# A change to a kernel

A Trainium2 kernel in Tile. Each change is traced through the code before it is run; then its result is given, and at the end why.

## The inputs

From the reference program:

~~~python
kernel_name = 'mk_adaln_attn_ffn_d1_seqx_r4_ac83b5'
~~~

The reference program's inputs, by name, type and shape:

~~~text
x: float32 [2, 1024, 256]
cond_8: float32 [2, 8]
L0_cond_W_base: float32 [256, 256]
L0_cond_b_base: float32 [256]
L0_cond_As: float32 [8, 16, 256]
L0_cond_Bs: float32 [8, 256, 16]
L0_attn_in_proj_w: float32 [1024, 256]
L0_attn_out_proj_w: float32 [256, 512]
L0_attn_conv_w_f: float32 [512, 4]
L0_attn_conv_b_f: float32 [512]
L0_attn_x_proj_w_f: float32 [48, 512]
L0_attn_dt_proj_w_f: float32 [512, 16]
L0_attn_dt_proj_b_f: float32 [512]
L0_attn_A_log_f: float32 [512, 16]
L0_attn_D_f: float32 [512]
L0_attn_conv_w_r: float32 [512, 4]
L0_attn_conv_b_r: float32 [512]
L0_attn_x_proj_w_r: float32 [48, 512]
L0_attn_dt_proj_w_r: float32 [512, 16]
L0_attn_dt_proj_b_r: float32 [512]
L0_attn_A_log_r: float32 [512, 16]
L0_attn_D_r: float32 [512]
L0_cond2_weight: float32 [8, 256, 256]
L0_cond2_mask: float32 [256, 256]
L0_cond2_bias: float32 [256]
L0_ffn_Wg: float32 [256, 8]
L0_ffn_bg: float32 [8]
L0_ffn_W1: float32 [8, 256, 1024]
L0_ffn_W2: float32 [8, 1024, 256]
L0_ffn_W3: float32 [8, 256, 1024]
~~~

## The kernel

This version passes the check below. Parts that the changes do not touch are left out, as marked.

~~~python
from contextlib import ExitStack
from functools import partial
import concourse.bass as bass
import concourse.tile as tile
from concourse import mybir
from concourse.bass import ds, ts
from concourse.masks import make_identity, make_upper_triangular
from concourse._compat import with_exitstack
F32 = mybir.dt.float32
BF16 = mybir.dt.bfloat16
I32 = mybir.dt.int32
AF = mybir.ActivationFunctionType
ALU = mybir.AluOpType
AX = mybir.AxisListType
PSUM = bass.MemoryType.PSUM
P = 128
B, L, DM = 2, 1024, 256
NT = B * L
DI, NS, DTR, DC = 512, 16, 16, 4
NE, HF = 8, 1024
TC = 512
KD = DM // P
KI = DI // P
KH = HF // P
NCH = L // TC
PADX = DC - 1
QW = 32
NI = P // QW
NG = NS // NI
NQ = DI // QW
LORA_SCALE = 2.0
# ... lines 32 to 35 left out
WBUFS = 3
ROW_B, ROW_C, ROW_DT, XROWS = 0, 32, 64, 80
# ... lines 38 to 61 left out
):
    nc = tc.nc
    const = ctx.enter_context(tc.tile_pool(name="const", bufs=1))
    ident = const.tile([P, P], F32, name="ident")
    make_identity(nc, ident)
    xT = const.tile([P, KD, NT], F32, name="xT")
    xT_src = xT_in.rearrange("(k p) t -> p k t", p=P)
    wbotT = const.tile([P, B, KD, DM], F32, name="wbotT")
    c2_bias_sb = const.tile([P, KD], F32, name="c2_bias_sb")
    moe_dram = ctx.enter_context(tc.tile_pool(name="moe_dram", bufs=1, space=bass.MemoryType.DRAM))
    yrows = moe_dram.tile([NT + P, DM], F32, name="yrows")
    xrows = moe_dram.tile([NT + P, DM], F32, name="xrows")
    xrows0 = moe_dram.tile([L, DM], F32, name="xrows0")
    in_eff = const.tile([P, B, KD, 2 * DI], F32, name="in_eff")
    xp = const.tile([P, KI, L + 2 * PADX], F32, name="xp")
    wg_sb = const.tile([P, KD, NE], F32, name="wg_sb")
    bg_sb = const.tile([P, NE], F32, name="bg_sb")
    logits = const.tile([P, NTT, NE], F32, name="logits")
    consumed = const.tile([P, NE], F32, name="consumed")
    eid = const.tile([P, WBUFS + NBLK], F32, name="eid")
    ctl = const.tile([P, 2, NBLK], I32, name="ctl")
    pair = ctx.enter_context(tc.tile_pool(name="pair", bufs=2))
    small = ctx.enter_context(tc.tile_pool(name="small", bufs=2))
    mamba = ExitStack()
# ... lines 86 to 91 stand in the diff
            dict(
                conv_w=mconst.tile([P, KI, DC], F32, name=f"conv_w_{tag}"),
                conv_b=mconst.tile([P, KI], F32, name=f"conv_b_{tag}"),
                xprojT=mconst.tile([P, KI, XROWS], F32, name=f"xprojT_{tag}"),
                dtprojT=mconst.tile([XROWS, DI], F32, name=f"dtprojT_{tag}"),
                dt_b=mconst.tile([P, KI], F32, name=f"dt_b_{tag}"),
                a=mconst.tile([P, NQ, NG], F32, name=f"a_{tag}"),
                d=mconst.tile([P, KI], F32, name=f"d_{tag}"),
# ... lines 100 to 123 stand in the diff
        for k in range(DC):
# ... lines 125 to 235 stand in the diff
        ident[0:NS, 0:NS]
        .rearrange("n (i s) -> n i s", s=NG)
# ... lines 238 to 268 stand in the diff
                ps, in_eff[:, b, k, ts(m, P)], xT[:, k, cols], start=(k == 0), stop=(k == KD - 1)
            )
    def step(product, act=(), hold=1, vector=(), pool=(), then=()):
        return dict(
            product=product,
            act=list(act),
            hold=hold,
            vector=list(vector),
            pool=list(pool),
            then=list(then),
            ready=lambda: True,
        )
    def step_in(b, c, m):
        box = {}
        def product():
            box["ps"] = bank(f"px_{b}_{c}_{m}")
            project(box["ps"], b, m, ds(b * L + c * TC, TC))
        def evict():
            nc.scalar.activation(
                xp[:, m, ds(PADX + c * TC, TC)],
                box["ps"],
                AF.Identity,
                bias=in_bias[:, m : m + 1],
            )
        return step(product, [evict])
    szs = {}
    def step_gate(i, m):
        b, rev, c = order[i]
        box = {}
        def product():
            if m == 0:
                szs[i] = pair.tile([P, KI, TC], F32, tag="sz", name=f"sz_{i}")
            box["ps"] = bank(f"pz_{i}_{m}")
            project(box["ps"], b, KI + m, ds(b * L + c * TC, TC))
        def evict():
            nc.scalar.activation(
                szs[i][:, m, :], box["ps"], AF.Identity, bias=in_bias[:, KI + m : KI + m + 1]
# ... lines 306 to 312 stand in the diff
        blk = blocks[i] = {}
        blk["xc"] = xc = pair.tile([P, KI, TC], F32, tag="xc", name=f"xc_{nm}")
        out = []
        def conv(d):
            box = {}
            def product():
                box["ps"] = bank(f"pcv_{nm}_{d}")
                for k in range(DC):
                    off = c * TC + (2 * PADX - k if rev else k)
                    nc.tensor.matmul(
                        box["ps"],
                        cdiag[:, d, k, :],
                        xp[:, d, ds(off, TC)],
                        start=(k == 0),
# ... lines 327 to 344 stand in the diff
                box["e"] = small.tile([P, TC], F32, tag=tag, name=f"silu_{tag}_{nm}")
                nc.scalar.activation(box["e"], v, AF.Exp, scale=-1.0)
            def act2():
                nc.scalar.activation(box["e"], box["e"], AF.Ln, bias=1.0)
            def act3():
                nc.scalar.activation(box["e"], box["e"], AF.Exp, scale=-1.0)
            def multiply():
                nc.gpsimd.tensor_tensor(v, v, box["e"], ALU.mult)
                blk["gated"] = blk.get("gated", 0) + counts
            return [act1, act2, act3], multiply
        def also(st, acts, multiply):
            st.setdefault("also", []).append(step(None, acts, pool=[multiply]))
        def x_proj():
# ... lines 358 to 370 stand in the diff
                nc.scalar.copy(blk["xdbl"], box["ps"][0:XROWS, :])
            def write_c():
                blk["crow"] = dram.tile([NI, NG * TC], F32, tag="crow", name=f"crow_{nm}")
                nc.sync.dma_start(
                    blk["crow"].rearrange("i (s t) -> (i s) t", s=NG),
# ... lines 376 to 381 stand in the diff
                    blk["c4"][:, s, :],
# ... lines 383 to 392 stand in the diff
                nc.tensor.matmul(
                    box["ps"],
                    w["dtprojT"][ROW_DT : ROW_DT + DTR, ts(d, P)],
                    blk["xdbl"][ROW_DT : ROW_DT + DTR, :],
                    start=True,
                    stop=True,
                )
# ... lines 400 to 409 stand in the diff
                nc.scalar.activation(tile_("ev"), box["ps"], AF.Abs, bias=bias)
            def act1():
                nc.scalar.activation(box["ev"], box["ev"], AF.Exp, scale=-1.0)
            def act2():
                nc.scalar.activation(tile_("u"), box["ev"], AF.Identity, bias=1.0)
            def act3():
                nc.scalar.activation(tile_("av"), box["u"], AF.Ln)
# ... lines 417 to 443 stand in the diff
                out[d]["act"] += acts
                out[d]["pool"].append(multiply)
                if rev and d in (1, 2):
                    also(out[d], *silu(szs[i][:, d - 1, :], tags[d - 1]))
            out[-1]["hold"] = len(out[-1]["act"])
        if i + 1 < nblk and order[i + 1][1] != rev:
            out[-1]["pool"] += [partial(conv_diagonals, 1 - rev, d) for d in range(KI)]
        out.append(x_proj())
# ... lines 452 to 458 stand in the diff
        box = {}
        def product():
            assert (i, KI - 1) in taken
            box["ps"] = bank(f"po_{i}_{m}")
            for k in range(KI):
                nc.tensor.matmul(
                    box["ps"],
                    out_projT_sb[:, k, ts(m, P)],
                    ysums[c][:, k, :],
                    start=(k == 0),
                    stop=(k == KI - 1),
                )
        def evict():
            x_m = xT[:, m, ds(b * L + c * TC, TC)]
            nc.vector.tensor_tensor(x_m, x_m, box["ps"], ALU.add)
        return step(product, hold=0, vector=[evict])
    taken = set()
    states, ysums, hbs, spreads, das, quads = {}, {}, {}, {}, {}, {}
    def broadcast_b(i):
        b4 = blocks[i]["b4"] = ps_b.tile([P, NG, TC], F32, tag="b4", name=f"b4_{i}")
        for s in range(NG):
            nc.tensor.matmul(
                b4[:, s, :],
                sel[:, s].rearrange("n i c -> n (i c)"),
                blocks[i]["xdbl"][ROW_B : ROW_B + NS, :],
                start=True,
                stop=True,
            )
    def spread(j):
        i, g = divmod(j, NQ)
        rows = blocks[i]["rows"]
        assert blocks[i].get("written", 0) > g // NI, (i, g)
        out = []
        for w, tag in enumerate(("dt4", "dtx4")):
            t = ring.tile([P, TC], F32, tag=tag, name=f"{tag}_{j}")
            nc.sync.dma_start(
                t, rows[w, ts(g, QW), :].unsqueeze(0).to_broadcast([NI, QW, TC])
            )
            out.append(t)
        spreads[j] = out
    def decay(j, s):
        if j >= total:
            return
        i, g = divmod(j, NQ)
        da = das[j, s] = ps_a.tile([P, TC], F32, tag="da", name=f"da_{j}_{s}")
        a = dirs[order[i][1]]["a"]
        nc.scalar.activation(da, spreads[j][0], AF.Exp, scale=a[:, g, s : s + 1])
    def inject(j):
        i, g = divmod(j, NQ)
        b, rev, c = order[i]
        if i % NCH == 0 and g == 0:
            states[b, rev] = small.tile([P, NQ, NG], F32, tag="state", name=f"state_{i}")
        hb = hbs[j] = hpool.tile([P, NG, TC], F32, tag="hb", name=f"hb_{j}")
# ... lines 512 to 522 left out
    def scan(j, s):
        i, g = divmod(j, NQ)
        b, rev, c = order[i]
        turned = -1 if rev else 1
        h_s = hbs[j][:, s, ::turned]
        nc.vector.tensor_tensor_scan(
            h_s,
            das.pop((j, s))[:, ::turned],
            h_s,
            0.0 if i % NCH == 0 else states[b, rev][:, g, s : s + 1],
            ALU.mult,
            ALU.add,
        )
    def readout(j):
        i, g = divmod(j, NQ)
        b, rev, c = order[i]
# ... lines 539 to 544 stand in the diff
        for s in range(NG):
            eng = nc.vector if s == NG - 1 else nc.gpsimd
            eng.tensor_tensor(hb[:, s, :], hb[:, s, :], blocks[i]["c4"][:, s, :], ALU.mult)
    def add_states(group):
        i, g = divmod(group[0], NQ)
        b, rev, c = order[i]
        d = g // NI
        w, xc = dirs[rev], blocks[i]["xc"]
        if g % NI == 0:
            yp = quads[i] = ps_y.tile([P, TC], F32, tag="yp", name=f"yp_{i}_{d}")
            nc.tensor.matmul(
                yp, w["ddiag"][:, d, :], xc[:, d, :], start=True, stop=False, skip_group_check=True
# ... lines 557 to 561 left out
        yp = quads[i]
# ... lines 563 to 576 left out
    def take(i, d):
        b, rev, c = order[i]
        if not rev and d == 0:
            ysums[c] = pair.tile([P, KI, TC], F32, tag="ysum", name=f"ysum_{i}")
        yp, ysum = quads[i], ysums[c]
# ... lines 582 to 587 left out
    def last_out(m, ks):
        if m not in outs:
            if m == 0:
                outs[m] = ps_m.tile([P, TC], F32, tag="mm", name="po_last_0")
            else:
                b_left.append(ps_b.tile([P, NG, TC], F32, tag="b4", name="b_left"))
# ... lines 594 to 604 left out
    NQC = TC // P
# ... lines 606 to 665 left out
        start, evict = banked([P, NQC, NE], logits_product, partial(logits_evict, t=t), f"plog_{t}")
        out.append(step(start, hold=0, vector=[evict]))
# ... lines 668 to 751 left out
        rest = f32(n2)
# ... lines 753 to 780 left out
        box = {}
# ... lines 782 to 847 left out
        own = tiles(f32(n2 * NE), i=2, t=nt, e=NE)
        at, over, off = f32(n2), f32(n2), f32(n2)
# ... lines 850 to 870 left out
        after = tiles(f32(nb * NE), k=nb, e=NE)
        AB = [P, nb, NE]
        cols = ds(WBUFS + j0, nb)
# ... lines 874 to 936 left out
        index = index_of[ph] = const.tile([P, nb], I32, name=f"index_{ph}")
# ... lines 938 to 989 left out
    def load_weights(j):
        if j < WBUFS:
            wbufs.append(
                (
                    pair.tile([P, KD, HF], F32, tag="sz", name=f"w1_{j}"),
                    pair.tile([P, KD, HF], F32, tag="xc", name=f"w3_{j}"),
                    pair.tile([P, KH, DM], F32, tag="c4", name=f"w2_{j}"),
                )
            )
        e = nc.sync.value_load(ctl[0:1, 0, j : j + 1], min_val=0, max_val=NE - 1)
        how = {}
        if j >= WBUFS:
            how["cond"] = nc.sync.value_load(ctl[0:1, 1, j : j + 1], min_val=0, max_val=1)
        w1_sb, w3_sb, w2_sb = wbufs[j % WBUFS]
# ... lines 1004 to 1027 stand in the diff
        first = [step_in(0, 1, m) for m in range(KI)] if i == 0 else []
        out = [step_out(i - 1, m) for m in range(KD)] if i and order[i - 1][1] else []
        between = []
        if i + 1 in new:
            between += [step_in(b + 1, 1, m) for m in range(KI)]
        if i + 2 in new:
            between += [step_in(b + 1, 0, m) for m in range(KI)]
        if i + 2 < nblk and order[i + 2][1]:
# ... lines 1036 to 1038 left out
        *conv, x_proj, d0, d1, d2, d3 = steps_prepare(i + 1)
        assert len(conv) == KI
        deltas = [d0, d1, d2, d3]
        tail = []
        if i + 3 == nblk:
            tail = t01[:2]
        elif i + 2 == nblk:
            between, tail = t01[2:] + t00[:1], t00[1:2]
        rest = [x_proj]
        for st in deltas:
            rest += [st, between.pop(0) if between else None]
        return first + conv[:2] + out + conv[2:] + rest + between + tail
# ... lines 1051 to 1060 stand in the diff
            small.tile([P, TC], F32, tag=tag, name=f"route_{tag}") for tag in ("dt", "ev", "u")
        ]
        free = [0] * len(slots)
        def f32(n):
            k = next(k for k in range(len(slots)) if free[k] + n <= TC)
            free[k] += n
            return slots[k][:, free[k] - n : free[k]]
        half = small.tile([P, 2 * TC], BF16, tag="av", name="route_av")
        used = [0]
        def bf16(n):
            used[0] += n
            assert used[0] <= 2 * TC
            return half[:, used[0] - n : used[0]]
        hoff = [
            small.tile([P, NT0, P], BF16, tag=tag, name=f"hoff_0_{tag}") for tag in ("dt", "ev")
# ... lines 1076 to 1078 left out
        halves = small.tile([P, 2, DM], F32, tag="av", name="zeros")
# ... lines 1080 to 1091 left out
        def f():
            for k in keys:
                for g in r0[k]:
                    g()
# ... lines 1096 to 1105 left out
    beside(last_block, 5, sp=[zero_spare])
    beside(last_block, 0, act=[route_first])
    beside(last_block, 1, vector=run("first"))
    beside(last_block, 2, vector=run("second"))
    beside(last_block, 3, vector=run("picked", "cum"))
    beside(last_block, 4, act=run("exp"))
    beside(last_block, 5, pool=run("denominator"))
    beside(last_block, 6, vector=run("inverse", "counts", "ends"))
    beside(last_block, 7, vector=run("places"), pool=run("gates"))
    beside(last_block, 8, vector=run("blocks"))
    beside(last_block, 9, vector=run("experts"), pool=run("hot_0"))
    beside(last_block, 10, pool=run("hot_1", "values"))
    beside(last_block, 13, pool=run("index") + [lambda: gather(0, r0["xg"][:, 0, :])])
    beside(last_block, 14, pool=[lambda: gather(1, r0["xg"][:, 1, :])])
# ... lines 1120 to 1136 stand in the diff
    def begin(st):
        nonlocal held
        st["product"]()
        held = st["hold"] + len(st["vector"])
        for one in [st, *st.get("also", ())]:
            for k, f in enumerate(one["act"]):
                frees = one is st and k < st["hold"]
                act_q.append((f, frees, one if k == len(one["act"]) - 1 else None))
        vec_q.extend(st["vector"])
    def after_act(j, st):
        if st["pool"]:
            pool_q.extend((f, st if k == len(st["pool"]) - 1 else None) for k, f in enumerate(st["pool"]))
        else:
            after_pool(j, st)
    def after_pool(j, st):
        for k, f in enumerate(st["then"]):
            if f:
                sp_q.setdefault(j + (1 if st["pool"] else 1 + k), []).append(f)
    def next_act(j):
        nonlocal held
        f, frees, st = act_q.pop(0)
        f()
# ... lines 1159 to 1181 stand in the diff
        injects.pop(0)()
        if ("act", j) in takes:
# ... lines 1184 to 1190 stand in the diff
            broadcast_b(i + 1)
        if steps and (not steps[0] or not held and steps[0]["ready"]()):
# ... lines 1193 to 1198 stand in the diff
            if g0 % NI == NI - 2:
                rev0 = order[i0][1]
                takes["vec" if rev0 else "act", j + 1 if rev0 else j + 2] = partial(
                    take, i0, g0 // NI
                )
        if j + KD >= total:
            last_out(j + KD - total, range(KI - 1))
        for s in range(NG):
            scan(j, s)
# ... lines 1208 to 1215 stand in the diff
            elif s == NG - 2:
                for f in more["vector"]:
                    f()
# ... lines 1219 to 1225 stand in the diff
        for f in more["pool"]:
            f()
        readout(j)
        pin(mark)
    assert not (steps or act_q or pool_q or vec_q or sp_q or extra or takes)
    NH = HF // TC
    def hidden(j, n, xs, pa, pb, h):
        w1_sb, w3_sb, _ = wbufs[j % WBUFS]
        for w_sb, ps in ((w1_sb, pa), (w3_sb, pb)):
            for k in range(KD):
                nc.tensor.matmul(
                    ps, xs[:, k, :], w_sb[:, k, ts(n, TC)], start=(k == 0), stop=(k == KD - 1)
# ... lines 1238 to 1240 left out
    mark = len(traced)
# ... lines 1242 to 1245 left out
    pt = b_left[0][:, 0, 0:DM].rearrange("p (k t) -> p k t", k=KD)
# ... lines 1247 to 1261 left out
    moe = ctx.enter_context(tc.tile_pool(name="moe", bufs=1, **own))
    ps_ab = ctx.enter_context(tc.tile_pool(name="ps_ab", bufs=2, space=PSUM, **own))
    ps_t = ctx.enter_context(tc.tile_pool(name="ps_t", bufs=2, space=PSUM, **own))
    ps_o = ctx.enter_context(tc.tile_pool(name="ps_o", bufs=2, space=PSUM, **own))
    def scale(j):
# ... lines 1267 to 1269 left out
    def turn(j):
        xg = coming.pop(j)
        pt = ps_t.tile([P, KD, P], F32, tag="t", name=f"pxs_{j}")
# ... lines 1273 to 1283 left out
    def turn_hidden(j, h):
        hT = work.tile([P, KH, P], F32, tag="hT", name=f"hT_{j}")
        per = TC // P
        for n in range(NH):
            pt = ps_t.tile([P, per, P], F32, tag="t", name=f"phT_{j}_{n}")
            for k in range(per):
                nc.tensor.transpose(pt[:, k, :], h[n][:, ts(k, P)], ident)
            copy = nc.scalar.copy if n % 2 == 0 else nc.vector.tensor_copy
# ... lines 1292 to 1315 left out
        made.append(moe.tile([P, n], dtype, name=f"route_{len(made)}"))
# ... lines 1317 to 1343 left out
    mark = len(traced)
    for j in range(2, GATHERS):
        fetch(j)
    xs, before = r0["xs"], None
# ... lines 1348 to 1382 left out
        before = h
    second_layer(NBLK - 1, turn_hidden(NBLK - 1, before))
    pin(mark)
    yrs = [pair.tile([P, L // P, DM], F32, tag="ysum", name=f"yr_{b}") for b in range(B)]
# ... lines 1387 to 1417 left out
        xp = a[f"L0_attn_x_proj_w_{s}"]
# ... lines 1419 to 1460 left out
~~~

## The check

Each version is built for the chip and then run in the instruction-level simulator with its race detector on. The run must end, and the outputs must be finite and agree with the reference within bounds. A version can fail by a data race, a semaphore race, a deadlock, NaN or inf, wrong values, a read of memory that it has not written, or a refusal by the build. The simulator fills memory that was never written with NaN and refuses most reads of bytes that still belong to an earlier tile. Tile gives a tile its slot at its first write; tiles of one tag take their slots in the order in which the code first writes them, while other ready work may be reordered; a deadlock over slots is found when the kernel is built.

## Change 1, to the kernel above

~~~diff
--- before.py
+++ after.py
@@ -86,6 +86,8 @@
     dram = mamba.enter_context(tc.tile_pool(name="dram", bufs=2, space=bass.MemoryType.DRAM))
     mconst = mamba.enter_context(tc.tile_pool(name="mconst", bufs=1))
     in_bias = mconst.tile([P, 2 * KI], F32, name="in_bias")
+    out_projT_sb = mconst.tile([P, KI, DM], F32, name="out_projT_sb")
+    fold = mconst.tile([P, QW], F32, name="fold")
     dirs = []
     for tag, (conv_w, conv_b, xprojT, dtprojT, dt_b, a_log, d_skip) in (("f", dir_f), ("r", dir_r)):
         dirs.append(
@@ -100,24 +102,27 @@
                 ddiag=mconst.tile([P, KI, P], F32, name=f"ddiag_{tag}"),
             )
         )
-    def load_dir(rev):
+    def load_dir(rev, eng):
         conv_w, conv_b, xprojT, dtprojT, dt_b, a_log, d_skip = (dir_f, dir_r)[rev]
         w = dirs[rev]
-        nc.scalar.dma_start(w["conv_w"], conv_w.rearrange("(k p) c -> p k c", p=P))
-        nc.scalar.dma_start(w["conv_b"], conv_b)
-        nc.scalar.dma_start(w["xprojT"], xprojT.rearrange("(k p) m -> p k m", p=P))
-        nc.scalar.dma_start(w["dtprojT"][ROW_DT : ROW_DT + DTR, :], dtprojT)
-        nc.scalar.dma_start(w["dt_b"], dt_b)
+        eng.dma_start(w["conv_w"], conv_w.rearrange("(k p) c -> p k c", p=P))
+        eng.dma_start(w["conv_b"], conv_b)
+        eng.dma_start(w["xprojT"], xprojT.rearrange("(k p) m -> p k m", p=P))
+        eng.dma_start(w["dtprojT"][ROW_DT : ROW_DT + DTR, :], dtprojT)
+        eng.dma_start(w["dt_b"], dt_b)
         for i in range(NI):
-            nc.scalar.dma_start(
+            eng.dma_start(
                 w["a"][ts(i, QW)], a_log[:, ts(i, NG)].rearrange("(g c) s -> c g s", c=QW)
             )
-        nc.scalar.dma_start(w["d"], d_skip)
-    def ready_dir(rev):
+        eng.dma_start(w["d"], d_skip)
+    def ready_a(rev):
+        a = dirs[rev]["a"]
+        nc.scalar.activation(a, a, AF.Exp)
+    def ready_d(rev, ds_=range(KI)):
         w = dirs[rev]
-        nc.scalar.activation(w["a"], w["a"], AF.Exp)
-        nc.gpsimd.tensor_scalar(w["a"], w["a"], -1.0, None, ALU.mult)
-        for d in range(KI):
+        if 0 in ds_:
+            nc.gpsimd.tensor_scalar(w["a"], w["a"], -1.0, None, ALU.mult)
+        for d in ds_:
             nc.gpsimd.tensor_scalar(w["ddiag"][:, d, :], ident, w["d"][:, d : d + 1], None, ALU.mult)
     cdiag = mconst.tile([P, KI, DC, P], F32, name="cdiag")
     def conv_diagonals(rev, d):
@@ -125,111 +130,73 @@
             nc.gpsimd.tensor_scalar(
                 cdiag[:, d, k, :], ident, dirs[rev]["conv_w"][:, d, k : k + 1], None, ALU.mult
             )
-    with (
-        tc.tile_pool(name="fold_sb", bufs=1) as fsb,
-        tc.tile_pool(name="c2", bufs=1) as c2,
-        tc.tile_pool(name="fold_ps", bufs=2, space=PSUM) as fps,
-    ):
-        w_baseT_sb = fsb.tile([P, KD, DM], F32, name="w_baseT_sb")
-        asT_sb = fsb.tile([P, KD, P], F32, name="asT_sb")
-        bsT_sb = fsb.tile([P, DM], F32, name="bsT_sb")
-        crow_sb = fsb.tile([P, B], F32, name="crow_sb")
-        b_base_sb = fsb.tile([P, KD], F32, name="b_base_sb")
-        in_projT_sb = fsb.tile([P, KD, 2 * DI], F32, name="in_projT_sb")
-        nc.sync.dma_start(asT_sb, asT.rearrange("(k p) m -> p k m", p=P))
-        nc.sync.dma_start(bsT_sb, bsT)
-        nc.sync.dma_start(crow_sb, cond_rows)
-        nc.sync.dma_start(w_baseT_sb, w_baseT.rearrange("(k p) m -> p k m", p=P))
-        nc.sync.dma_start(b_base_sb, b_base)
-        load_dir(0)
-        for n in range(2):
-            nc.sync.dma_start(
-                in_projT_sb[:, :, ts(n, DI)],
-                in_projT[:, ts(n, DI)].rearrange("(k p) m -> p k m", p=P),
-            )
-            nc.sync.dma_start(xT[:, :, ds(n * TC, TC)], xT_src[:, :, ds(n * TC, TC)])
-        for d in range(KI):
-            conv_diagonals(0, d)
-        as_ps = fps.tile([P, DM], F32, tag="w", name="as_ps")
-        for k in range(KD):
-            nc.tensor.transpose(as_ps[:, ts(k, P)], asT_sb[:, k, :], ident)
-        as_sb = fsb.tile([P, DM], F32, name="as_sb")
-        nc.vector.tensor_copy(as_sb, as_ps)
-        bsT_w = fsb.tile([P, B, DM], F32, name="bsT_w")
-        w_eff = fsb.tile([P, B, KD, DM], F32, name="w_eff")
-        def effective(b):
-            nc.vector.tensor_scalar(
-                bsT_w[:, b, :], bsT_sb, crow_sb[:, b : b + 1], LORA_SCALE, ALU.mult, ALU.mult
-            )
-            for m in range(KD):
-                pw = fps.tile([P, DM], F32, tag="w", name=f"pw_{b}_{m}")
-                for k in range(KD):
-                    cols = ts(k, P)
-                    nc.tensor.matmul(
-                        pw[:, cols], bsT_w[:, b, ts(m, P)], as_sb[:, cols], start=True, stop=False
-                    )
-                    nc.tensor.matmul(
-                        pw[:, cols], w_baseT_sb[:, k, ts(m, P)], ident, start=False, stop=True
-                    )
-                nc.vector.tensor_copy(w_eff[:, b, m, :], pw)
-        def effective_in(b, n):
-            for k in range(KD):
-                pe = fps.tile([P, DI], F32, tag="e", name=f"pe_{b}_{k}_{n}")
-                for m in range(KD):
-                    nc.tensor.matmul(
-                        pe,
-                        w_eff[:, b, m, ts(k, P)],
-                        in_projT_sb[:, m, ts(n, DI)],
-                        start=(m == 0),
-                        stop=(m == KD - 1),
-                    )
-                nc.vector.tensor_copy(in_eff[:, b, k, ts(n, DI)], pe)
-        def bias_in(n):
-            pib = fps.tile([P, KI], F32, tag="w", name=f"pib_{n}")
-            for m in range(KI):
-                for k in range(KD):
-                    nc.tensor.matmul(
-                        pib[:, m : m + 1],
-                        in_projT_sb[:, k, ds(n * DI + m * P, P)],
-                        b_base_sb[:, k : k + 1],
-                        start=(k == 0),
-                        stop=(k == KD - 1),
-                    )
-            nc.vector.tensor_copy(in_bias[:, ts(n, KI)], pib)
-        effective(0)
-        effective_in(0, 0)
-        bias_in(0)
-        for b in range(B):
-            if b:
-                effective(b)
-                effective_in(b, 0)
-            effective_in(b, 1)
-        bias_in(1)
-        c2_w_sb = c2.tile([P, NE, KD, DM], F32, name="c2_w_sb")
-        c2_m_sb = c2.tile([P, KD, DM], F32, name="c2_m_sb")
-        y_sb = c2.tile([P, B * NE], F32, name="y_sb")
-        nc.sync.dma_start(y_sb, cond.partition_broadcast(P))
-        nc.sync.dma_start(c2_bias_sb, c2_bias)
-        nc.sync.dma_start(c2_m_sb, c2_maskT.rearrange("(k p) o -> p k o", p=P))
-        for k in range(KD):
-            nc.sync.dma_start(
-                c2_w_sb[:, :, k, :], c2_wT[:, ts(k, P), :].rearrange("g p o -> p g o")
-            )
-        for b in range(B):
-            wb = wbotT[:, b]
-            for g in range(NE):
-                y_bg = y_sb[:, b * NE + g : b * NE + g + 1]
-                if g == 0:
-                    nc.vector.tensor_scalar(wb, c2_w_sb[:, g], y_bg, None, ALU.mult)
-                else:
-                    nc.vector.scalar_tensor_tensor(wb, c2_w_sb[:, g], y_bg, wb, ALU.mult, ALU.add)
-            nc.vector.tensor_tensor(wb, wb, c2_m_sb, ALU.mult)
-    ready_dir(0)
-    load_dir(1)
-    out_projT_sb = mconst.tile([P, KI, DM], F32, name="out_projT_sb")
-    nc.sync.dma_start(out_projT_sb, out_projT.rearrange("(k p) m -> p k m", p=P))
-    for b in range(1, B):
-        nc.sync.dma_start(xT[:, :, ds(b * L, L)], xT_src[:, :, ds(b * L, L)])
+    own = dict(reuse_waits="tile")
+    ps_b = mamba.enter_context(tc.tile_pool(name="ps_b", bufs=1, space=PSUM, **own))
+    ps_a = mamba.enter_context(tc.tile_pool(name="ps_a", bufs=2, space=PSUM, **own))
+    ps_y = mamba.enter_context(tc.tile_pool(name="ps_y", bufs=1, space=PSUM, **own))
+    ps_m = mamba.enter_context(tc.tile_pool(name="ps_m", bufs=1, space=PSUM, **own))
+    banks_of = {"da": ps_a, "yp": ps_y, "mm": ps_m}
+    first_banks = []
+    def bank(name):
+        tag = first_banks.pop(0) if first_banks else "mm"
+        return banks_of[tag].tile([P, TC], F32, tag=tag, name=name)
+    traced = nc.cur_bb.bb.instructions
+    pinned = {}
+    def pin(start):
+        no_sync = mybir.DependencyInfo(
+            mybir.DependencyClass.NoSync, mybir.DependencyReason.DATA
+        )
+        for ins in traced[start:]:
+            if ins.engine in pinned:
+                tc.add_manual_dep(ins, pinned[ins.engine], no_sync, reason="in order")
+            pinned[ins.engine] = ins.name
+    mark = len(traced)
+    early = ExitStack()
+    c2 = early.enter_context(tc.tile_pool(name="c2", bufs=1))
+    fsb = early.enter_context(tc.tile_pool(name="fold_sb", bufs=1))
+    c2_w_sb = c2.tile([P, NE, KD, DM], F32, name="c2_w_sb")
+    c2_m_sb = c2.tile([P, KD, DM], F32, name="c2_m_sb")
+    y_sb = c2.tile([P, B * NE], F32, name="y_sb")
+    w_baseT_sb = fsb.tile([P, KD, DM], F32, name="w_baseT_sb")
+    asT_sb = fsb.tile([P, KD, P], F32, name="asT_sb")
+    bsT_sb = fsb.tile([P, DM], F32, name="bsT_sb")
+    crow_sb = fsb.tile([P, B], F32, name="crow_sb")
+    b_base_sb = fsb.tile([P, KD], F32, name="b_base_sb")
+    as_sb = fsb.tile([P, DM], F32, name="as_sb")
+    bsT_w = fsb.tile([P, B, DM], F32, name="bsT_w")
+    in_projT_sb = pair.tile([P, KD, 2 * DI], F32, tag="sz", name="in_projT_sb")
+    w_eff = pair.tile([P, 2, B, KD, DM], F32, tag="ysum", name="w_eff")[:, 0]
+    def load_half(n):
+        nc.sync.dma_start(
+            in_projT_sb[:, :, ts(n, DI)],
+            in_projT[:, ts(n, DI)].rearrange("(k p) m -> p k m", p=P),
+        )
+    def load_x(t0, n):
+        nc.sync.dma_start(xT[:, :, ds(t0, n)], xT_src[:, :, ds(t0, n)])
+    nc.sync.dma_start(asT_sb, asT.rearrange("(k p) m -> p k m", p=P))
+    nc.sync.dma_start(bsT_sb, bsT)
+    nc.sync.dma_start(crow_sb, cond_rows)
+    nc.sync.dma_start(w_baseT_sb, w_baseT.rearrange("(k p) m -> p k m", p=P))
+    nc.sync.dma_start(b_base_sb, b_base)
+    load_dir(0, nc.scalar)
+    load_half(0)
+    load_x(0, TC)
+    nc.sync.dma_start(y_sb, cond.partition_broadcast(P))
+    nc.sync.dma_start(c2_bias_sb, c2_bias)
+    for g in range(NE):
+        nc.sync.dma_start(c2_w_sb[:, g], c2_wT[g].rearrange("(k p) o -> p k o", p=P))
+    nc.sync.dma_start(c2_m_sb, c2_maskT.rearrange("(k p) o -> p k o", p=P))
+    load_half(1)
+    load_x(TC, TC)
+    nc.gpsimd.memset(xp[:, :, 0:PADX], 0.0)
+    nc.gpsimd.memset(xp[:, :, PADX + L : L + 2 * PADX], 0.0)
+    ON_PE = 1
+    for d in (ON_PE, 0, 2, 3):
+        conv_diagonals(0, d)
+    for b in range(B):
+        nc.vector.tensor_scalar(
+            bsT_w[:, b, :], bsT_sb, crow_sb[:, b : b + 1], LORA_SCALE, ALU.mult, ALU.mult
+        )
     sel = dirs[0]["dtprojT"][0:NS, :].rearrange("n (s i c) -> n s i c", s=NG, i=NI)
     nc.vector.tensor_copy(
         sel.rearrange("n s i c -> n i s c"),
@@ -238,31 +205,72 @@
         .unsqueeze(3)
         .to_broadcast([NS, NI, NG, QW]),
     )
-    fold = mconst.tile([P, QW], F32, name="fold")
     nc.vector.tensor_reduce(fold, ident.rearrange("p (i c) -> p c i", c=QW), AX.X, ALU.add)
-    nc.sync.dma_start(wg_sb, wg.rearrange("(k p) e -> p k e", p=P))
-    nc.sync.dma_start(bg_sb, bg.partition_broadcast(P))
-    own = dict(reuse_waits="tile")
-    hpool = mamba.enter_context(tc.tile_pool(name="hpool", bufs=4, **own))
-    ring = mamba.enter_context(tc.tile_pool(name="ring", bufs=3, **own))
-    ps_b = mamba.enter_context(tc.tile_pool(name="ps_b", bufs=1, space=PSUM, **own))
-    ps_a = mamba.enter_context(tc.tile_pool(name="ps_a", bufs=2, space=PSUM, **own))
-    ps_y = mamba.enter_context(tc.tile_pool(name="ps_y", bufs=1, space=PSUM, **own))
-    ps_m = mamba.enter_context(tc.tile_pool(name="ps_m", bufs=1, space=PSUM, **own))
+    first_banks += ["yp"]
+    as_ps = bank("as_ps")[:, 0:DM]
+    for k in range(KD):
+        nc.tensor.transpose(as_ps[:, ts(k, P)], asT_sb[:, k, :], ident)
+    nc.vector.tensor_copy(as_sb, as_ps)
+    def effective_product(b, m, pw):
+        for k in range(KD):
+            cols = ts(k, P)
+            nc.tensor.matmul(
+                pw[:, cols], bsT_w[:, b, ts(m, P)], as_sb[:, cols], start=True, stop=False
+            )
+            nc.tensor.matmul(
+                pw[:, cols], w_baseT_sb[:, k, ts(m, P)], ident, start=False, stop=True
+            )
+    def in_product(b, k, n, pe):
+        for m in range(KD):
+            nc.tensor.matmul(
+                pe,
+                w_eff[:, b, m, ts(k, P)],
+                in_projT_sb[:, m, ts(n, DI)],
+                start=(m == 0),
+                stop=(m == KD - 1),
+            )
+    def bias_product(n, pib):
+        for m in range(KI):
+            for k in range(KD):
+                nc.tensor.matmul(
+                    pib[:, m : m + 1],
+                    in_projT_sb[:, k, ds(n * DI + m * P, P)],
+                    b_base_sb[:, k : k + 1],
+                    start=(k == 0),
+                    stop=(k == KD - 1),
+                )
+    wbot = [(b, g) for g in range(NE) for b in range(B)] + [(b, NE) for b in range(B)]
+    def make_wbot(n):
+        for b, g in [wbot.pop(0) for _ in range(n)]:
+            wb = wbotT[:, b]
+            if g == NE:
+                nc.vector.tensor_tensor(wb, wb, c2_m_sb, ALU.mult)
+                continue
+            y_bg = y_sb[:, b * NE + g : b * NE + g + 1]
+            if g == 0:
+                nc.vector.tensor_scalar(wb, c2_w_sb[:, g], y_bg, None, ALU.mult)
+            else:
+                nc.vector.scalar_tensor_tensor(wb, c2_w_sb[:, g], y_bg, wb, ALU.mult, ALU.add)
+    first_banks += ["da", "da", "mm", "yp", "da"]
+    for m in range(KD):
+        pw = bank(f"pw_0_{m}")[:, 0:DM]
+        effective_product(0, m, pw)
+        nc.vector.tensor_copy(w_eff[:, 0, m, :], pw)
+    for k in range(KD):
+        pe = bank(f"pe_0_{k}_0")
+        in_product(0, k, 0, pe)
+        (nc.vector.tensor_copy, nc.scalar.copy)[k](in_eff[:, 0, k, 0:DI], pe)
+    pib = bank("pib_0")[:, 0:KI]
+    bias_product(0, pib)
+    nc.vector.tensor_copy(in_bias[:, 0:KI], pib)
+    ready_a(0)
+    ready_d(0)
+    AHEAD = 2
     order = []
     for b in range(B):
         order += [(b, 0, c) for c in range(NCH)] + [(b, 1, c) for c in reversed(range(NCH))]
     nblk = len(order)
     total = nblk * NQ
-    starting = True
-    turn_no = [0]
-    def bank(name):
-        turn_no[0] += 1
-        if starting and turn_no[0] % 3:
-            return ps_a.tile([P, TC], F32, tag="da", name=name)
-        return ps_m.tile([P, TC], F32, tag="mm", name=name)
-    nc.gpsimd.memset(xp[:, :, 0:PADX], 0.0)
-    nc.gpsimd.memset(xp[:, :, PADX + L : L + 2 * PADX], 0.0)
     def project(ps, b, m, cols):
         for k in range(KD):
             nc.tensor.matmul(
@@ -306,7 +314,7 @@
             )
         return step(product, [evict])
     blocks = {}
-    def steps_prepare(i):
+    def steps_prepare(i, spares={}):
         b, rev, c = order[i]
         w = dirs[rev]
         nm = f"{b}_{rev}_{c}"
@@ -327,18 +335,10 @@
                         stop=(k == DC - 1),
                     )
             def evict():
-                done = nc.scalar.activation(
-                    xc[:, d, :],
-                    box["ps"],
-                    AF.Silu if starting else AF.Identity,
-                    bias=w["conv_b"][:, d : d + 1],
+                nc.scalar.activation(
+                    xc[:, d, :], box["ps"], AF.Identity, bias=w["conv_b"][:, d : d + 1]
                 )
-                if starting and d == KI - 1:
-                    exp_and_log_after(done)
             return step(product, [evict])
-        def exp_and_log_after(done):
-            with tc.issue_after(done.ins):
-                nc.scalar.preload_act_table_set("natural_log_exp_and_others")
         def silu(v, tag, counts=0):
             box = {}
             def act1():
@@ -358,13 +358,14 @@
             box = {}
             def product():
                 box["ps"] = bank(f"pd_{nm}")
-                for k in range(KI):
+                ks = FIRST_TURN if i == 0 else range(KI)
+                for k in ks:
                     nc.tensor.matmul(
                         box["ps"][0:XROWS, :],
                         w["xprojT"][:, k, :],
                         xc[:, k, :],
-                        start=(k == 0),
-                        stop=(k == KI - 1),
+                        start=(k == ks[0]),
+                        stop=(k == ks[-1]),
                     )
             def evict():
                 blk["xdbl"] = small.tile([XROWS, TC], F32, tag="xdbl", name=f"xdbl_{nm}")
@@ -376,6 +377,7 @@
                     blk["xdbl"][ROW_C : ROW_C + NS, :],
                 )
             def read_c(s):
+                assert ("hb", i) not in taken
                 if s == 0:
                     blk["c4"] = pair.tile([P, NG, TC], F32, tag="c4", name=f"c4_{nm}")
                 nc.sync.dma_start(
@@ -383,10 +385,10 @@
                     blk["crow"][:, ts(s, TC)].unsqueeze(1).to_broadcast([NI, QW, TC]),
                 )
             reads = [partial(read_c, s) for s in range(NG)]
-            st = step(product, [evict], then=[write_c, None, *reads])
+            st = step(product, [evict], then=[write_c, *([None] if i != 1 else []), *reads])
             st["ready"] = lambda: blk.get("gated") == KI
             return st
-        def delta(d):
+        def delta(d, spare=None):
             box = {}
             def product():
                 box["ps"] = bank(f"pt_{nm}_{d}")
@@ -400,10 +402,12 @@
                 if d == 0:
                     blk["rows"] = dram.tile([2, DI, TC], F32, tag="rows", name=f"rows_{nm}")
             def tile_(tag):
+                if spare:
+                    box[tag] = spare[:, ("dt", "u", "ev", "av").index(tag), :]
+                    return box[tag]
                 box[tag] = small.tile([P, TC], F32, tag=tag, name=f"{tag}_{nm}_{d}")
                 return box[tag]
             bias = w["dt_b"][:, d : d + 1]
-            adder = nc.vector if starting and d < 2 else nc.gpsimd
             def evict1():
                 nc.scalar.activation(tile_("dt"), box["ps"], AF.Relu, bias=bias)
             def evict2():
@@ -417,27 +421,30 @@
             def act4():
                 nc.scalar.activation(box["u"], box["u"], AF.Identity, bias=-1.0)
             def add1():
-                adder.tensor_tensor(box["ev"], box["ev"], box["u"], ALU.subtract)
+                nc.gpsimd.tensor_tensor(box["ev"], box["ev"], box["u"], ALU.subtract)
             def add2():
-                adder.tensor_tensor(box["av"], box["av"], box["ev"], ALU.add)
+                nc.gpsimd.tensor_tensor(box["av"], box["av"], box["ev"], ALU.add)
             def add3():
-                adder.tensor_tensor(box["dt"], box["dt"], box["av"], ALU.add)
+                nc.gpsimd.tensor_tensor(box["dt"], box["dt"], box["av"], ALU.add)
             def add4():
-                adder.tensor_tensor(box["u"], box["dt"], xc[:, d, :], ALU.mult)
+                nc.gpsimd.tensor_tensor(box["u"], box["dt"], xc[:, d, :], ALU.mult)
             def write1():
                 nc.sync.dma_start(blk["rows"][0, ts(d, P), :], box["dt"])
             def write2():
                 blk["wrote"] = nc.sync.dma_start(blk["rows"][1, ts(d, P), :], box["u"])
                 blk["written"] = d + 1
-            return step(
-                product,
-                [evict1, evict2, act1, act2, act3, act4],
-                hold=2,
-                pool=[add1, add2, add3, add4],
-                then=[write1, write2],
+            return dict(
+                step(
+                    product,
+                    [evict1, evict2, act1, act2, act3, act4],
+                    hold=2,
+                    pool=[add1, add2, add3, add4],
+                    then=[write1, write2],
+                ),
+                box=box,
             )
         out += [conv(d) for d in range(KI)]
-        if not starting:
+        if i:
             tags = ("ev", "u", "av", "dt")
             for d, tag in enumerate(tags):
                 acts, multiply = silu(xc[:, d, :], tag, 1)
@@ -452,7 +459,7 @@
         if rev:
             for d in (2, 3):
                 also(out[-1], *silu(szs[i][:, d, :], tags[d]))
-        out += [delta(d) for d in range(KI)]
+        out += [delta(d, spares.get(d)) for d in range(KI)]
         return out
     def step_out(i, m):
         b, rev, c = order[i]
@@ -539,6 +546,7 @@
         hb = hbs[j]
         if i % NCH != NCH - 1:
             nc.gpsimd.tensor_copy(states[b, rev][:, g, :], hb[:, :, 0 if rev else TC - 1])
+        taken.add(("hb", i))
         if j + 1 < total:
             nc.gpsimd.tensor_tensor(hb, hb, blocks[i]["c4"], ALU.mult)
             return
@@ -1004,24 +1012,108 @@
         nc.sync.dma_start(w1_sb, w1[ds(e, 1)].rearrange("o (k p) h -> p (o k) h", p=P), **how)
         nc.sync.dma_start(w3_sb, w3[ds(e, 1)].rearrange("o (k p) h -> p (o k) h", p=P), **how)
         nc.sync.dma_start(w2_sb, w2[ds(e, 1)].rearrange("o (k p) m -> p (o k) m", p=P), **how)
-    with tc.high_priority():
-        last = []
-        for st in [step_in(0, 0, m) for m in range(KI)] + steps_prepare(0):
-            st["product"]()
-            for f in st["act"] + st["pool"]:
-                f()
-            if st["pool"]:
-                for f in st["then"]:
-                    f()
+    FIRST_TURN = (2, 3, 0, ON_PE)
+    px_first = ps_b.tile([P, KI, TC], F32, tag="b4", name="px_first")
+    for m in FIRST_TURN:
+        project(px_first[:, m, :], 0, m, ds(0, TC))
+        nc.scalar.activation(
+            xp[:, m, ds(PADX, TC)], px_first[:, m, :], AF.Identity, bias=in_bias[:, m : m + 1]
+        )
+    spares = {
+        d: pair.tile([P, 4, TC], F32, tag=tag, name=f"first_dt_{d}") for d, tag in ((2, "c4"), (3, "sz"))
+    }
+    first_block = steps_prepare(0, spares)
+    blk, w = blocks[0], dirs[0]
+    xc = blk["xc"]
+    make_wbot(4)
+    for d in FIRST_TURN[:-1]:
+        for k in range(DC):
+            taps, tap = xp[:, d, ds(k, TC)], w["conv_w"][:, d, k : k + 1]
+            if k == 0:
+                nc.vector.tensor_scalar(xc[:, d, :], taps, tap, None, ALU.mult)
             else:
-                last += [f for f in st["then"] if f]
-            if blocks[0].get("written") == 2 and last:
-                with tc.issue_after(blocks[0]["wrote"].ins):
-                    for f in last:
-                        f()
-                last = []
-    starting = False
-    ready_dir(1)
+                nc.vector.scalar_tensor_tensor(
+                    xc[:, d, :], taps, tap, xc[:, d, :], ALU.mult, ALU.add
+                )
+        nc.scalar.activation(xc[:, d, :], xc[:, d, :], AF.Silu, bias=w["conv_b"][:, d : d + 1])
+    first_banks += ["da", "mm", "da", "da"]
+    pcv = bank("pcv_first")
+    for k in range(DC):
+        nc.tensor.matmul(
+            pcv, cdiag[:, ON_PE, k, :], xp[:, ON_PE, ds(k, TC)], start=(k == 0), stop=(k == DC - 1)
+        )
+    done = nc.scalar.activation(
+        xc[:, ON_PE, :], pcv, AF.Silu, bias=w["conv_b"][:, ON_PE : ON_PE + 1]
+    )
+    with tc.issue_after(done.ins):
+        nc.scalar.preload_act_table_set("natural_log_exp_and_others")
+    x_proj, d0, d1, d2, d3 = first_block[KI:]
+    x_proj["product"]()
+    for f in x_proj["act"]:
+        f()
+    write_c, *read_c = [f for f in x_proj["then"] if f]
+    write_c()
+    make_wbot(6)
+    d0["product"]()
+    pt = d0["box"]["ps"]
+    t0 = {
+        k: small.tile([P, TC], F32, tag=k, name=f"first_{k}") for k in ("dt", "ev", "u", "av")
+    }
+    bias = w["dt_b"][:, 0:1]
+    nc.scalar.activation(t0["ev"], pt, AF.Abs, bias=bias)
+    nc.scalar.activation(t0["ev"], t0["ev"], AF.Exp, scale=-1.0)
+    nc.scalar.activation(t0["av"], t0["ev"], AF.Ln, bias=1.0)
+    nc.vector.tensor_scalar(t0["dt"], pt, bias, 0.0, ALU.add, ALU.max)
+    nc.vector.tensor_scalar(t0["u"], t0["ev"], 1.0, 1.0, ALU.add, ALU.subtract)
+    nc.vector.tensor_tensor(t0["ev"], t0["ev"], t0["u"], ALU.subtract)
+    nc.vector.tensor_tensor(t0["dt"], t0["dt"], t0["ev"], ALU.add)
+    nc.vector.tensor_tensor(t0["dt"], t0["dt"], t0["av"], ALU.add)
+    nc.vector.tensor_tensor(t0["u"], t0["dt"], xc[:, 0, :], ALU.mult)
+    d0["box"].update(t0)
+    for f in d0["then"]:
+        f()
+    d1["product"]()
+    broadcast_b(0)
+    for f in d1["act"]:
+        f()
+    first_banks += ["da", "da"]
+    for st in (d2, d3):
+        st["product"]()
+        for f in st["act"][: st["hold"]]:
+            f()
+    def effective_1(ps):
+        for m in range(KD):
+            effective_product(1, m, ps[:, ts(m, DM)])
+    rest = [
+        (partial(bias_product, 1), in_bias[:, KI : 2 * KI]),
+        (effective_1, w_eff[:, 1].rearrange("p m c -> p (m c)")),
+    ]
+    rest += [(partial(in_product, 0, k, 1), in_eff[:, 0, k, DI : 2 * DI]) for k in range(KD)]
+    for n in range(2):
+        rest += [
+            (partial(in_product, 1, k, n), in_eff[:, 1, k, ts(n, DI)]) for k in range(KD)
+        ]
+    def rest_product(n):
+        product, out = rest.pop(0)
+        first_banks.append(n)
+        ps = bank(f"rest_{len(rest)}")[:, 0 : out.shape[-1]]
+        product(ps)
+        return lambda: nc.scalar.copy(out, ps)
+    evicts = [rest_product(n) for n in ("mm", "yp")]
+    make_wbot(len(wbot))
+    early.close()
+    hpool = mamba.enter_context(tc.tile_pool(name="hpool", bufs=4, **own))
+    ring = mamba.enter_context(tc.tile_pool(name="ring", bufs=3, **own))
+    for j in range(AHEAD):
+        spread(j)
+    for f in read_c:
+        f()
+    evicts[0]()
+    decay(0, 0)
+    decay(0, 1)
+    evicts[1]()
+    rest_acts = [rest_product(n) for n in ("mm", "yp")]
+    pin(mark)
     def background(i):
         b, rev, c = order[i]
         new = [k for k in range(1, nblk) if order[k][0] != order[k - 1][0]]
@@ -1051,10 +1143,20 @@
     t01, t00, t11 = (steps_rows(t) for t in (1, 0, NCH + 1))
     extra = {}
     def beside(i, g, **what):
-        at = extra.setdefault(i * NQ + g, dict(sp=[], act=[], vector=[], pool=[]))
+        at = extra.setdefault(i * NQ + g, dict(sp=[], act=[], pe=[], vector=[], pool=[]))
         for k, fs in what.items():
             at[k] += fs
     beside(5, 0, pool=[routing_constants])
+    beside(0, 2, sp=[lambda: load_dir(1, nc.sync)])
+    beside(0, 5, act=[lambda: ready_a(1)], pool=[lambda: ready_d(1, (0, 1))])
+    beside(0, 6, pool=[lambda: ready_d(1, (2, 3))])
+    for k in range(2):
+        beside(0, 5 + k, sp=[partial(load_x, L + k * TC, TC)])
+    def load_last():
+        nc.sync.dma_start(out_projT_sb, out_projT.rearrange("(k p) m -> p k m", p=P))
+        nc.sync.dma_start(wg_sb, wg.rearrange("(k p) e -> p k e", p=P))
+        nc.sync.dma_start(bg_sb, bg.partition_broadcast(P))
+    beside(0, 8, sp=[load_last])
     r0 = {}
     def route_first():
         slots = [
@@ -1120,17 +1222,6 @@
     for k in range(4):
         beside(last_block, 11 + k, sp=[partial(load_first, k)])
     beside(last_block, 14, sp=[lambda: load_weights(1)])
-    traced = nc.cur_bb.bb.instructions
-    pinned = {}
-    def pin(start):
-        no_sync = mybir.DependencyInfo(
-            mybir.DependencyClass.NoSync, mybir.DependencyReason.DATA
-        )
-        for ins in traced[start:]:
-            if ins.engine in pinned:
-                tc.add_manual_dep(ins, pinned[ins.engine], no_sync, reason="in order")
-            pinned[ins.engine] = ins.name
-    AHEAD = 2
     ACT_CAP, POOL_CAP = 4, 2
     steps, held = [], 0
     act_q, pool_q, vec_q, takes, sp_q = [], [], [], {}, {}
@@ -1159,23 +1250,22 @@
         held -= frees
         if st:
             after_act(j, st)
-    mark = len(traced)
-    broadcast_b(0)
-    for j in range(AHEAD):
-        spread(j)
-    decay(0, 0)
-    decay(0, 1)
-    pin(mark)
+    act_q += [(f, False, None) for f in rest_acts]
+    pool_q += [(f, d1 if f is d1["pool"][-1] else None) for f in d1["pool"]]
+    for st in (d2, d3):
+        act_q += [(f, False, st if f is st["act"][-1] else None) for f in st["act"][st["hold"] :]]
+    START = 1
+    beside(0, 0, pe=[partial(rest_product, n) for n in ("mm", "yp")])
     for j in range(total):
         mark = len(traced)
         i, g = divmod(j, NQ)
-        if g == 0:
+        if j == max(START, i * NQ):
             steps += background(i)
         for f in sp_q.pop(j, ()):
             f()
         if j + AHEAD < total:
             spread(j + AHEAD)
-        more = extra.pop(j, dict(sp=[], act=[], vector=[], pool=[]))
+        more = extra.pop(j, dict(sp=[], act=[], pe=[], vector=[], pool=[]))
         for f in more["sp"]:
             f()
         injects = inject(j)
@@ -1184,7 +1274,7 @@
             act_q.insert(0, (takes.pop(("act", j)), False, None))
         for _ in range(min(ACT_CAP, len(act_q))):
             next_act(j)
-        late = min(2, len(act_q))
+        late = [partial(next_act, j)] * min(2, len(act_q))
         for f in more["act"]:
             f()
         if g == NQ - 1 and i + 1 < nblk:
@@ -1193,6 +1283,8 @@
             st = steps.pop(0)
             if st:
                 begin(st)
+        if more["pe"]:
+            late = [f() for f in more["pe"]]
         if j and g % 2 == 0:
             add_states((j - 2, j - 1))
             i0, g0 = divmod(j - 2, NQ)
@@ -1208,8 +1300,7 @@
             if injects:
                 injects.pop(0)()
             if s >= NG - 2 and late:
-                next_act(j)
-                late -= 1
+                late.pop(0)()
             decay(j + (s + 2) // NG, (s + 2) % NG)
             if s == 1 and ("vec", j) in takes:
                 takes.pop(("vec", j))()
@@ -1219,7 +1310,9 @@
             elif s == NG - 1 and vec_q:
                 vec_q.pop(0)()
                 held -= 1
-        for f, st in [pool_q.pop(0) for _ in range(min(POOL_CAP, len(pool_q)))]:
+        if rest:
+            act_q[0:0] = [(rest_product(n), False, None) for n in ("mm", "yp")]
+        for f, st in [pool_q.pop(0) for _ in range(min(POOL_CAP if j else 2 * POOL_CAP, len(pool_q)))]:
             f()
             if st:
                 after_pool(j, st)
~~~

### Trace

1. The hunks in order.
   - `out_projT_sb` and `fold` move up inside mconst.
   - `load_dir` takes an engine. `ready_dir` splits into `ready_a` (ACT) and `ready_d` (GpSimd).
   - The fold block and its PSUM pool `fold_ps` go. The PSUM pools, `pin` and `bank` with `first_banks` come early. `c2` and `fold_sb` live in `early`. `in_projT_sb` takes tag sz and `w_eff` takes tag ysum.
   - `sel` and `fold` stay. Fold products become functions, and `make_wbot` is cut into pieces.
   - `steps_prepare` takes `spares`; x_proj runs in `FIRST_TURN` order; block 1 drops one `None`; an assert guards `read_c`; `delta` carries its box.
   - Block 0 is hand-written, followed by `rest`, `early.close()`, hpool and ring.
   - Loads of direction 1, x of batch 1, out_proj and wg move beside the loop. The loop's background starts at j=1, with `pe` extras at j=0.

2. PSUM space: b4 is 4 banks, da 2, yp 1, mm 1, so 8. `px_first` [P,4,512] F32 fits b4. With `fold_ps` gone nothing more is needed.

3. Does `first_banks` stay aligned? `["yp"]` serves as_ps. The five after it serve pw_0_0, pw_0_1 (da), pe k=0 (mm), pe k=1 (yp), pib (da). The next four serve pcv (da), pd (mm), pt of d0 and d1 (da). Two more serve d2 and d3. The list is empty when `rest_product` appends and pops its own tag, so it is aligned.

4. Could a one-buffer bank deadlock? `rest` holds 1+1+2+4 = 8 items. Two products precede `evicts`, and each evict precedes the next tile of its tag. `rest_acts` products follow; their evicts are the first two `act_q` entries at j=0. The `pe` pair is then written, and its evicts replace `late` at s=2 and s=3. `if rest:` emits the last pair with evicts at the front of `act_q`, popped at j=1 before `begin`. The first mixer yp comes at j=2. Every tile is drained before its successor on the pinned queues, so no cycle forms.

5. Does closing `early` strand a reader? b_base_sb is read by `bias_product(1)`; bsT_w, as_sb and w_baseT_sb by `effective_1`. Those are `rest` items 0 and 1, traced by `evicts = [...]` before `early.close()`. `wbot` has 16+2 = 18 entries: 4, 6, then `make_wbot(len(wbot))` for 8, also before. The remaining six products read only w_eff and in_projT_sb, in pair. `w_eff[:, 1]` is written by `evicts[1]()` before the batch 1 products.

6. Pair slots (8 KiB each). sz: in_projT_sb, then first_dt_3, then the gates; in_projT_sb's last read is at j=0. c4: first_dt_2, c4_0, then c4_1, which needs d2's spare released; the trips in step 9 put d2's writes at j=3. ysum: w_eff is dead after j=0. The size of w_eff's tile is 2·2·2·256·4 = 8 KiB. Small tags: t0 and d1 take one slot of each tag, d2 and d3 use spares. No holder outlives its successor's need.

7. Block 0 arithmetic. Taps read columns k..k+511, at most 514; columns 0..2 are memset and 3..514 come from `xp[:, m, ds(PADX, TC)]`, so all are written. The vector chain sums conv_w[k]·taps as the diagonals did. Softplus: u = (ev+1)-1, ev-u, then dt+ev+av, the former sum reassociated. `d0["box"].update(t0)` supplies "dt" and "u" to write1 and write2, and `rows` exists because the product ran. `ks[0]` and `ks[-1]` are 2 and 1, matching start and stop.

8. PSUM rules. pt of d0 is read by ACT Abs and by VectorE max. The Trainium skill's PSUM page makes even read against read in one bank a collision. They are the same tile, however, and Tile's bank tracker orders two engines on one bank. In `effective_1` and `bias_product` a later start clears the bank's bits, but each earlier group has already finished, so nothing is lost. New GpSimd work touches SBUF only.

9. Does `spread` meet its assert on `written`? d0 gives 1 before `spread(0)`. At j=0 the pool cap is 4, so all of d1's adds run; `sp_q[1]` gives 2, and spread(4) comes at j=2. d2's acts end at j=1; adds run at 1 and 2, so written is 3 at j=3 against spread(8) at j=6. d3's acts end at j=2; adds run at 3 and 4, so 4 at j=5 against spread(12) at j=10.

10. Does block 1 arrive in time with the later start? step_in runs at j=1..4 and conv at 5..8. conv 3's four acts pop at j=9 and its multiply makes gated 4 at the end of j=9, so x_proj begins at 10 and d0 at 11. The four conv_diagonals drain from the pool by j=11. d0's six acts run at j=12 (4 plus late 2), adds at 12 and 13, writes at j=14. `sp_q.pop(j)` precedes `spread(16)` in that trip: met with nothing to spare.

11. c4 of block 1: x_proj's evict pops at j=11, so write_c is at 12 and, without the `None`, reads are at 13, 14, 15, 16. The read at 16 is traced before `readout(16)` adds ("hb", 1) and multiplies by c4. With the `None` the last would be at 17; the edit is what closes this.

12. Later blocks: gates in the left-out lines 1036 to 1038 may push a few steps past j=16. If four gates follow, block 2's convs begin near j=19 and x_proj near 25; reads then run 29..32, with j=32 still before `readout(32)`. The margin is thin, and the exact counts rest on left-out lines.

13. Moved loads. Direction 1 loads at j=2; conv_diagonals(1, ·) first runs from j=9, ready_a at j=5. `ready_d(1, (0, 1))` negates a once; the (2,3) call skips it. x of batch 1 loads at j=5 and 6, and its projections start in block 2. out_projT_sb loads at j=8, its first use after a reverse block. c2_w_sb is now loaded per g as [P,KD,DM], the shape `wb` takes. hpool lies over `early`'s region; Tile's tracking orders that reuse.

14. Weighed: no certain fault was found. The riskiest access is the last c4 slice of a block against its readout, closed for block 1 by `*([None] if i != 1 else [])`. The residual risk is the schedule slack in left-out lines, which would show as a build refusal. The forecast is a pass.

Verdict before the run: it passes the check (chance of passing: 77 in 100).

### Result

The version passed the check. It also gave the right result on a Trainium2 chip.

## Why change 1 passed

A near version read memory that it had not written, or went out of bounds:

~~~text
RuntimeError: Attempt to read data for sbuf tensor c4_0_0_1_914 (id: 129) accessed memory that's potentially conflicting with
  - first_dt_2_252 (line 1021, id: 57)
~~~

From that version to this one:

~~~diff
--- before.py
+++ after.py
@@ -378,4 +378,5 @@
                 )
             def read_c(s):
+                assert ("hb", i) not in taken
                 if s == 0:
                     blk["c4"] = pair.tile([P, NG, TC], F32, tag="c4", name=f"c4_{nm}")
@@ -385,5 +386,5 @@
                 )
             reads = [partial(read_c, s) for s in range(NG)]
-            st = step(product, [evict], then=[write_c, None, *reads])
+            st = step(product, [evict], then=[write_c, *([None] if i != 1 else []), *reads])
             st["ready"] = lambda: blk.get("gated") == KI
             return st
@@ -546,4 +547,5 @@
         if i % NCH != NCH - 1:
             nc.gpsimd.tensor_copy(states[b, rev][:, g, :], hb[:, :, 0 if rev else TC - 1])
+        taken.add(("hb", i))
         if j + 1 < total:
             nc.gpsimd.tensor_tensor(hb, hb, blocks[i]["c4"], ALU.mult)
@@ -1050,5 +1052,5 @@
     for f in x_proj["act"]:
         f()
-    write_c, _, *read_c = x_proj["then"]
+    write_c, *read_c = [f for f in x_proj["then"] if f]
     write_c()
     make_wbot(6)
~~~

The tightest place is block 1's C tile. `c4` has two slots: `first_dt_2` takes one, `c4_0_0_0` the other, and `c4_0_0_1` reuses the first.

With background starting at j=1, block 1's four `step_in` run at 1 to 4 and its convs at 5 to 8. `gated` reaches 4 at the end of j=9, x_proj begins at 10, and its evict pops at 11. For a step without pool work, as x_proj is, `after_pool` queues entry k at j+1+k. So `write_c` falls at 12, and without the `None` the slices load at 13, 14, 15 and 16. `sp_q.pop(j, ())` runs before `readout(j)`, so all four precede `readout(16)`.

The near version kept `None`, putting the loads at 14 to 17. `readout(16)` multiplies by the whole tile while slice 3 is still unloaded, so those bytes still belong to `first_dt_2`, as its message says. The message names only the tiles; `readout` is the one reader of `c4` in the printed code, and at j=16 it reads the whole tile. `*([None] if i != 1 else [])` removes the late trip. The `taken` assert only checks the order, and the unpacking change gives block 0 the same four reads.

The rule, a slot's bytes belong to the earlier tile until rewritten, comes from the message and the check.

The trace in hindsight. Step 11 decided it: its loads at 13 to 16, and 17 with the `None`, recount correctly, and the near version's message bears them out. The chains under it also recount: step 4's eight `rest` items, step 5's 4 + 6 + 8 = 18, step 9's `written` 2, 3, 4 at j=1, 3, 5, and step 10's writes at j=14 just before `spread(16)`.



Step 12 rested on left-out lines and an assumed count of gates; the pass shows later blocks meet their readouts, without confirming its trip numbers. Step 13's reuse of the closed region rested on Tile's tracking, and the run raised no conflict there. The chip result confirms the pass independently of the simulator.

To carry over. When a change starts a software-pipelined queue one trip later, recount each queued load, including `None` placeholders, against the trip whose compute first reads the whole tile. Check the last slice, not the first.
